# A change to a kernel

A Trainium2 kernel in Tile for eight cores. Each change is traced through the code before it is run; then its result is given, and at the end why.

## The inputs

From the reference program:

~~~python
kernel_name = 'mk_seq_postln_d2_jaxref_r8_374d21'
~~~

The reference program's inputs, by name, type and shape, before any split over the cores:

~~~text
L0_attn_x: bfloat16 [32, 256, 128]
L0_attn_W_qkv: bfloat16 [384, 128]
L0_attn_b_qkv: bfloat16 [384]
L0_attn_W_out: bfloat16 [128, 128]
L0_attn_b_out: bfloat16 [128]
L0_ffn_gate_w: bfloat16 [8, 128]
L0_ffn_w1: bfloat16 [8, 128, 128]
L0_ffn_b1: bfloat16 [8, 128]
L0_ffn_w2: bfloat16 [8, 128, 128]
L0_ffn_b2: bfloat16 [8, 128]
L0_ffn_w3: bfloat16 [8, 128, 128]
L0_ffn_b3: bfloat16 [8, 128]
L0_ffn_sw1: bfloat16 [128, 128]
L0_ffn_sb1: bfloat16 [128]
L0_ffn_sw2: bfloat16 [128, 128]
L0_ffn_sb2: bfloat16 [128]
L0_ffn_sw3: bfloat16 [128, 128]
L0_ffn_sb3: bfloat16 [128]
L1_attn_w_qkv: bfloat16 [128, 384]
L1_attn_b_qkv: bfloat16 [384]
L1_attn_w_out: bfloat16 [128, 128]
L1_attn_b_out: bfloat16 [128]
L1_attn_w_gate: bfloat16 [128, 128]
L1_attn_b_gate: bfloat16 [128]
L1_attn_pos_bias: bfloat16 [44, 16]
L1_ffn_gate_w: bfloat16 [8, 128]
L1_ffn_expert_w: bfloat16 [8, 128, 128]
~~~

## The kernel

This version passes the check below.

~~~python
import numpy as np
import ml_dtypes
import concourse.bass as bass
import concourse.tile as tile
from concourse import mybir
F32 = mybir.dt.float32
BF = mybir.dt.bfloat16
OP = mybir.AluOpType
ACTF = mybir.ActivationFunctionType
AX = mybir.AxisListType
EPS = 1e-5
SLOTS = [4, 3, 2, 1, 0, 8, 6, 16, 12, 32, 24, 64, 48, 128, 96, 192]
PAD = 192
def input_shard_spec():
    return {"L0_attn_x": (("core_a", "core_b", "hbm"), None, None)}
def _bf(a):
    return np.asarray(a, np.float32).astype(ml_dtypes.bfloat16)
def _host_consts():
    h = np.arange(16)
    slopes = 2.0 ** (-h / 2.0)
    i = np.arange(128)
    T = np.exp(-slopes[None, :, None] * np.abs(i[:, None, None] - i[None, None, :]))
    ident = np.eye(128)
    bones = np.zeros((128, 16))
    bones[np.arange(128), np.arange(128) // 8] = 1.0
    sel = np.zeros((128, 8, 128))
    for e in range(8):
        sel[e, e, :] = 1.0
    n = np.arange(256)
    lo, hi = n < 128, n >= 128
    pat = np.stack([np.where(hi, n - 128, 0), np.where(hi, 1, 0), np.where(lo, 128 - n, 0), np.where(lo, 1, 0)]).astype(np.float64)
    augq = np.zeros((4, 32, 256))
    augq[:, 8:12] = pat
    augq[:, 12:16] = pat
    augk = np.zeros((4, 4, 32, 256))
    r8 = np.sqrt(8.0)
    for g in range(4):
        for j in range(4):
            s = slopes[4 * g + j] * r8
            v = np.stack([np.where(lo, -s, 0), np.where(lo, -s * (128 - n), 0), np.where(hi, -s, 0), np.where(hi, -s * (n - 128), 0)])
            vh = _bf(v).astype(np.float64)
            vl = v - vh
            augk[g, j, 8:12] = vh
            augk[g, j, 12:16] = vl
    augq = augq.reshape(128, 256)
    augk = augk.transpose(1, 2, 0, 3).reshape(128, 1024)
    c = np.concatenate([ident, bones, sel.reshape(128, 1024), augq, augk], axis=1)
    return _bf(c), _bf(T.reshape(128, 2048)), np.eye(128, dtype=np.float32)
C_ID, C_BO, C_SEL, C_AQ, C_AK, C_END = 0, 128, 144, 1168, 1424, 2448
def kernel(tc, ins, outs):
    nc = tc.nc
    out = outs[0]
    hc, hT, hI = _host_consts()
    d_c = nc.inline_tensor(hc, name="kc_consts")
    d_T = nc.inline_tensor(hT, name="kc_alibi")
    d_I = nc.inline_tensor(hI, name="kc_ident")
    V, S, P, G = nc.vector, nc.scalar, nc.tensor, nc.gpsimd
    from contextlib import ExitStack
    st = ExitStack()
    with st:
        cp = st.enter_context(tc.sbuf_pool(name="const", bufs=1))
        wp = st.enter_context(tc.sbuf_pool(name="work", bufs=2))
        ps = st.enter_context(tc.psum_pool(name="ps", bufs=1))
        dp = st.enter_context(tc.tile_pool(name="dr", bufs=1, space=bass.MemoryType.DRAM))
        st.enter_context(tc.manual_schedule(engines={mybir.EngineType.Activation}))
        BUFS = {"mm": 2, "s2": 2, "o": 1, "y": 1}
        def bank(tag, shape, dt=F32):
            return ps.tile(shape, dt, tag=tag, bufs=BUFS[tag], name=tag)
        stA = cp.tile([128, 128], BF, name="stA")
        stB = cp.tile([128, 128], BF, name="stB")
        wqe = cp.tile([128, 2, 4, 4, 32], BF, name="wqe")
        V.memset(stA[:], 0.0)
        G.memset(wqe[:], 0.0)
        V.memset(stB[:], 0.0)
        x_sb = cp.tile([128, 8, 128], BF, name="x_sb")
        xv = ins["L0_attn_x"].rearrange("b (t p) c -> p (b t) c", p=128)
        cc_t = cp.tile([128, C_END], BF, name="cc_t")
        wq_sb = cp.tile([128, 3, 128], BF, name="wq_sb")
        bqkv = ins["L0_attn_b_qkv"]
        b1qkv = ins["L1_attn_b_qkv"]
        LD = nc.sync.dma_start
        LD(out=wq_sb[:], in_=ins["L0_attn_W_qkv"].rearrange("(k p) i -> p k i", p=128))
        S.dma_start(out=cc_t[:, 0:C_SEL], in_=d_c[:, 0:C_SEL])
        LD(out=x_sb[:, 0:4, :], in_=xv[:, 0:4, :])
        LD(out=stA[4:12, :].rearrange("g (j r) -> g j r", j=4)[:, :, 0:8], in_=bqkv[0:256].rearrange("(g j d) -> g j d", g=8, j=4))
        LD(out=stA[0:1, :], in_=ins["L0_attn_b_out"][:].unsqueeze(0))
        LD(out=stA[1:2, :], in_=bqkv[256:384].unsqueeze(0))
        S.dma_start(out=cc_t[:, C_AQ:C_END], in_=d_c[:, C_AQ:C_END])
        LD(out=cc_t[:, C_SEL:C_AQ], in_=d_c[:, C_SEL:C_AQ])
        T_sb = cp.tile([128, 16, 128], BF, name="T_sb")
        LD(out=T_sb[:, 0:4], in_=d_T[:, 0:512].rearrange("p (h n) -> p h n", h=4))
        LD(out=T_sb[:, 4:16], in_=d_T[:, 512:2048].rearrange("p (h n) -> p h n", h=12))
        LD(out=x_sb[:, 4:8, :], in_=xv[:, 4:8, :])
        wo_sb = cp.tile([128, 128], BF, name="wo_sb")
        LD(out=wo_sb[:], in_=ins["L0_attn_W_out"][:, :])
        LD(out=stA[2:3, :], in_=ins["L1_attn_b_out"][:].unsqueeze(0))
        LD(out=stA[3:4, :].rearrange("o (d h) -> o d h", d=8), in_=b1qkv[256:384].rearrange("(h d) -> d h", h=16).unsqueeze(0), allow_slow_non_contiguous=True)
        for nm, r, k in [("L0_ffn_b1", 0, 8), ("L0_ffn_sb1", 8, 1), ("L0_ffn_b3", 9, 8), ("L0_ffn_sb3", 17, 1), ("L0_ffn_gate_w", 18, 8), ("L1_ffn_gate_w", 26, 8)]:
            LD(out=stB[r:r + k, :], in_=ins[nm][:].unsqueeze(0) if k == 1 else ins[nm][:, :])
        LD(out=stB[34:36, :], in_=b1qkv[0:256].rearrange("(k c) -> k c", k=2))
        LD(out=stB[36:37, :].rearrange("o (d h) -> o d h", d=8), in_=ins["L1_attn_b_gate"][:].rearrange("(h d) -> d h", h=16).unsqueeze(0), allow_slow_non_contiguous=True)
        idf = cp.tile([128, 128], F32, name="idf")
        LD(out=idf[:], in_=d_I[:, :])
        w1_sb = cp.tile([128, 9, 128], BF, name="w1_sb")
        w3_sb = cp.tile([128, 9, 128], BF, name="w3_sb")
        w2_sb = cp.tile([128, 9, 128], BF, name="w2_sb")
        b2a = cp.tile([128, 128], BF, name="b2a")
        G.memset(b2a[:], 0.0)
        for t, a, b in ((w1_sb, "L0_ffn_w1", "L0_ffn_sw1"), (w3_sb, "L0_ffn_w3", "L0_ffn_sw3"), (w2_sb, "L0_ffn_w2", "L0_ffn_sw2")):
            LD(out=t[:, 8, :], in_=ins[b][:, :])
            LD(out=t[:, 0:8, :], in_=ins[a].rearrange("e d i -> d e i"))
        LD(out=b2a[0:8, :], in_=ins["L0_ffn_b2"][:, :])
        LD(out=b2a[8:9, :], in_=ins["L0_ffn_sb2"][:].unsqueeze(0))
        pbb = cp.tile([128, 44, 16], BF, name="pbb")
        LD(out=pbb[:].rearrange("p a h -> p (a h)"), in_=ins["L1_attn_pos_bias"].rearrange("a h -> (a h)").partition_broadcast(128))
        wqkv1 = cp.tile([128, 384], BF, name="wqkv1")
        LD(out=wqkv1[:], in_=ins["L1_attn_w_qkv"][:, :])
        wg1 = cp.tile([128, 128], BF, name="wg1")
        LD(out=wg1[:], in_=ins["L1_attn_w_gate"][:, :])
        wo1 = cp.tile([128, 128], BF, name="wo1")
        wov = ins["L1_attn_w_out"].rearrange("(h d) o -> d h o", h=16)
        for d in range(8):
            LD(out=wo1[16 * d:16 * d + 16, :], in_=wov[d])
        ew_sb = cp.tile([128, 8, 128], BF, name="ew_sb")
        LD(out=ew_sb[:], in_=ins["L1_ffn_expert_w"].rearrange("e d c -> d e c"))
        vpad = dp.tile([4, PAD + 256, 128], BF, name="vpad")
        cdr = dp.tile([2, 8, 512], BF, name="cdr")
        zt = cp.tile([96, 256], BF, name="zt")
        G.memset(zt[:], 0.0)
        for b in range(4):
            LD(out=vpad[b, 0:PAD, :].rearrange("(p r) c -> p (r c)", p=96), in_=zt[:])
        mhalf = cp.tile([128, 4], F32, name="mhalf")
        G.memset(mhalf[:], -0.5)
        ident = cc_t[:, C_ID:C_ID + 128]
        bones = cc_t[:, C_BO:C_BO + 16]
        augq = cc_t[:, C_AQ:C_AQ + 256]
        augk = cc_t[:, C_AK:C_AK + 1024].rearrange("p (g n) -> p g n", g=4)
        sel = cc_t[:, C_SEL:C_SEL + 1024].rearrange("p (e m) -> p e m", e=8)
        wvT = cp.tile([128, 128], BF, name="wvT")
        pw = bank("mm", [128, 3, 128], BF)
        for k in range(3):
            P.transpose(pw[:, k, :], wq_sb[:, k, :], ident)
        for k in range(2):
            V.tensor_copy(out=wqe[:, k, :, :, 0:8], in_=pw[:, k, :].rearrange("p (g j d) -> p g j d", g=4, j=4))
        S.copy(wvT[:], pw[:, 2, :])
        xT = cp.tile([128, 1024], BF, name="xT")
        def load_xT(hf):
            px = bank("mm", [128, 4, 128], BF)
            for t in range(4):
                P.transpose(px[:, t, :], x_sb[:, 4 * hf + t, :], ident)
            V.tensor_copy(out=xT[:, hf * 512:(hf + 1) * 512], in_=px[:].rearrange("p t c -> p (t c)"))
        load_xT(0)
        pst = bank("mm", [128, 128], BF)
        P.transpose(pst[:], stA[:], ident)
        colA = cp.tile([128, 16], F32, name="colA")
        S.copy(colA[:], pst[:, 0:16])
        def bias_mm(dst, row, start, stop=False, lo=0, hi=128):
            P.matmul(dst, lhsT=sel[:, row, :], rhs=stA[:, lo:hi], start=start, stop=stop, skip_group_check=True)
        colB = cp.tile([128, 40], F32, name="colB")
        bgh = cp.tile([128, 1], F32, name="bgh")
        woT = cp.tile([128, 128], BF, name="woT")
        def late_prep():
            p2 = bank("mm", [128, 128], BF)
            P.transpose(p2[:], stB[:], ident)
            V.tensor_copy(out=colB[:], in_=p2[:, 0:40])
            V.tensor_scalar(out=bgh[:], in0=colB[:, 36:37], scalar1=0.5, scalar2=None, op0=OP.mult)
            p3 = bank("mm", [128, 128], BF)
            P.transpose(p3[:], wo_sb[:], ident)
            V.tensor_copy(out=woT[:], in_=p3[:])
        q_e = cp.tile([128, 4, 4, 256], BF, name="q_e")
        k_e = cp.tile([128, 4, 4, 256], BF, name="k_e")
        va = cp.tile([128, 8, 16, 9], BF, name="va")
        G.memset(va[:, :, :, 8:9], 1.0)
        def proj_v(hf):
            t = 4 * hf
            pv = bank("mm", [128, 4, 128])
            for u in range(4):
                P.matmul(pv[:, u, :], lhsT=xT[:, (t + u) * 128:(t + u + 1) * 128], rhs=wvT[:], start=True, stop=False, skip_group_check=True)
                bias_mm(pv[:, u, :], 1, False, True)
            V.tensor_copy(out=va[:, t:t + 4, :, 0:8], in_=pv[:].rearrange("p t (h d) -> p t h d", h=16))
        def proj_qk(hf, g):
            for k, dst in ((0, q_e), (1, k_e)):
                pq = bank("mm", [128, 512])
                P.matmul(pq[:], lhsT=wqe[:, k, g, :, :].rearrange("p j r -> p (j r)"), rhs=xT[:, hf * 512:(hf + 1) * 512], start=True, stop=True)
                aug = augq if k == 0 else augk[:, g, :]
                V.scalar_tensor_tensor(
                    out=dst[:, g, 2 * hf:2 * hf + 2, :], in0=pq[:].rearrange("p (b n) -> p b n", b=2),
                    scalar=colA[:, 4 + 4 * k + g:5 + 4 * k + g], in1=aug.unsqueeze(1).to_broadcast([128, 2, 256]),
                    op0=OP.add, op1=OP.add)
        x1 = cp.tile([128, 8, 128], F32, name="x1")
        def layer_norm(z, dst, nt, eng):
            stt = wp.tile([128, nt, 6], F32, tag="bnst", name="bnst")
            mv = wp.tile([128, nt, 2], F32, tag="bnmv", name="bnmv")
            for t in range(nt):
                V.bn_stats(out=stt[:, t, :], in_=z[:, t, :])
            for t in range(nt):
                V.bn_aggr(out=mv[:, t, :], in_=stt[:, t, :])
            rs = wp.tile([128, nt], F32, tag="rs", name="rs")
            G.tensor_scalar(out=rs[:], in0=mv[:, :, 1], scalar1=EPS, scalar2=None, op0=OP.add)
            G.tensor_tensor(out=rs[:], in0=rs[:], in1=mhalf[:, 0:nt], op=OP.pow)
            if eng == "V":
                for t in range(nt):
                    V.tensor_scalar(out=dst[:, t, :], in0=z[:, t, :], scalar1=mv[:, t, 0:1], scalar2=rs[:, t:t + 1], op0=OP.subtract, op1=OP.mult)
            else:
                nm = wp.tile([128, nt], F32, tag="nm", name="nm")
                V.scalar_tensor_tensor(out=nm[:], in0=mv[:, :, 0], scalar=-1.0, in1=rs[:], op0=OP.mult, op1=OP.mult)
                for t in range(nt):
                    if eng == "S" or (eng == "SG" and t % 2 == 0):
                        S.activation(out=dst[:, t, :], in_=z[:, t, :], func=ACTF.Identity, scale=rs[:, t:t + 1], bias=nm[:, t:t + 1])
                    else:
                        G.tensor_scalar(out=dst[:, t, :], in0=z[:, t, :], scalar1=rs[:, t:t + 1], scalar2=nm[:, t:t + 1], op0=OP.mult, op1=OP.add)
        o_cur = [None]
        def attn0(b, g, pool_t=False):
            if g == 0:
                o_cur[0] = bank("o", [128, 2, 16, 9])
            o = o_cur[0]
            for pr in range(2):
                p = wp.tile([128, 2, 2, 2, 128], BF, tag="p", bufs=4, name="p")
                s = bank("s2", [128, 2, 2, 2, 128])
                for mb in range(2):
                    for k in range(2):
                        nb = mb if k == 0 else 1 - mb
                        for jj in range(2):
                            j = 2 * pr + jj
                            r = slice(32 * j, 32 * j + 16)
                            P.matmul(s[:, jj, mb, k, :], lhsT=k_e[r, g, b, mb * 128:(mb + 1) * 128], rhs=q_e[r, g, b, nb * 128:(nb + 1) * 128], start=True, stop=True, tile_position=(32 * j, 0))
                S.activation(out=p[:], in_=s[:], func=ACTF.Exp, scale=float(8 ** -0.5))
                h = 4 * g + 2 * pr
                eng = G if (pool_t and pr == 1) else V
                eng.tensor_tensor(out=p[:, :, :, 0, :], in0=p[:, :, :, 0, :], in1=T_sb[:, h:h + 2, :].unsqueeze(2).to_broadcast([128, 2, 2, 128]), op=OP.mult)
                for jj in range(2):
                    for nb in range(2):
                        for mb in range(2):
                            P.matmul(o[:, nb, h + jj, :], lhsT=p[:, jj, mb, 0 if mb == nb else 1, :], rhs=va[:, 2 * b + mb, h + jj, :], start=(mb == 0), stop=(mb == 1))
        def attn0_fin(b):
            o = o_cur[0]
            r = wp.tile([128, 2, 16], F32, tag="rec", name="rec")
            V.reciprocal(out=r[:], in_=o[:, :, :, 8])
            at = wp.tile([128, 2, 16, 8], BF, tag="at", name="at")
            V.tensor_tensor(out=at[:], in0=o[:, :, :, 0:8], in1=r[:].unsqueeze(3).to_broadcast([128, 2, 16, 8]), op=OP.mult)
            pt = bank("mm", [128, 2, 128], BF)
            for t in range(2):
                P.transpose(pt[:, t, :], at[:, t].rearrange("p h d -> p (h d)"), ident)
            aT = wp.tile([128, 2, 128], BF, tag="aT", name="aT")
            V.tensor_copy(out=aT[:], in_=pt[:])
            py = bank("mm", [128, 2, 128])
            for t in range(2):
                P.matmul(py[:, t, :], lhsT=aT[:, t, :], rhs=woT[:], start=True, stop=False, skip_group_check=True)
                bias_mm(py[:, t, :], 0, False)
                P.matmul(py[:, t, :], lhsT=ident, rhs=x_sb[:, 2 * b + t, :], start=False, stop=True, skip_group_check=True)
            layer_norm(py[:], x1[:, 2 * b:2 * b + 2, :], 2, "V")
        gT = [colB[:, 18:26], colB[:, 26:34]]
        cTs = [[cp.tile([128 if l == 0 else 8, 512], BF, name=f"cT{l}{h}") for h in range(2)] for l in range(2)]
        def prep_cT():
            for h in range(2):
                G.memset(cTs[0][h][:], 0.0)
                G.memset(cTs[0][h][0:9, :], 1.0)
        def xpose32(src, nm):
            px = bank("mm", [128, 4, 128])
            for t in range(4):
                P.transpose(px[:, t, :], src[:, t, :], idf[:])
            t32 = wp.tile([128, 512], F32, tag="t32", bufs=1, name="t32")
            S.copy(t32[:], px[:].rearrange("p t c -> p (t c)"))
            tb = wp.tile([128, 512], BF, tag=nm, name=nm)
            V.tensor_copy(out=tb[:], in_=t32[:])
            return t32, tb
        def router(l, hf, t32):
            pl = bank("mm", [128, 4, 8])
            for t in range(4):
                P.matmul(pl[:, t, :], lhsT=t32[:, t * 128:(t + 1) * 128], rhs=gT[l], start=True, stop=True)
            lg = wp.tile([128, 4, 8], F32, tag="lg", name="lg")
            V.tensor_copy(out=lg[:], in_=pl[:])
            m8 = wp.tile([128, 4, 8], F32, tag="m8", name="m8")
            for t in range(4):
                V.max(out=m8[:, t, :], in_=lg[:, t, :])
            ex = wp.tile([128, 4, 8], F32, tag="ex", name="ex")
            V.tensor_tensor(out=ex[:], in0=lg[:], in1=m8[:, :, 0:1].to_broadcast([128, 4, 8]), op=OP.subtract)
            S.activation(out=ex[:], in_=ex[:], func=ACTF.Exp)
            mk = wp.tile([128, 4, 8], F32, tag="mk", name="mk")
            V.tensor_tensor(out=mk[:], in0=lg[:], in1=m8[:, :, 1:2].to_broadcast([128, 4, 8]), op=OP.is_ge)
            em = wp.tile([128, 4, 8], F32, tag="em", name="em")
            V.tensor_tensor(out=em[:], in0=ex[:], in1=mk[:], op=OP.mult)
            sm = wp.tile([128, 4], F32, tag="sm", name="sm")
            V.tensor_reduce(out=sm[:], in_=(ex if l == 0 else em)[:], axis=AX.X, op=OP.add)
            V.reciprocal(out=sm[:], in_=sm[:])
            c = wp.tile([128, 4, 8], BF, tag="c", name="c")
            V.tensor_tensor(out=c[:], in0=em[:], in1=sm[:].unsqueeze(2).to_broadcast([128, 4, 8]), op=OP.mult)
            pc = bank("mm", [8, 4, 128], BF)
            for t in range(4):
                P.transpose(pc[:, t, :], c[:, t, :], ident)
            cT = cTs[l][hf]
            V.tensor_copy(out=cT[0:8, :], in_=pc[:].rearrange("p t c -> p (t c)"))
            cB = wp.tile([128, 8, 512], BF, tag="cB", bufs=2, name="cB")
            if l == 0:
                nc.sync.dma_start(out=cdr[hf, :, :], in_=cT[0:8, :])
                nc.sync.dma_start(out=cB[:], in_=cdr[hf].partition_broadcast(128))
            else:
                for q in range(4):
                    pb = bank("s2", [128, 2, 512])
                    for u in range(2):
                        P.matmul(pb[:, u, :], lhsT=sel[0:8, 2 * q + u, :], rhs=cT[0:8, :], start=True, stop=True)
                    S.copy(cB[:, 2 * q:2 * q + 2, :], pb[:])
            return cT, cB
        x2 = cp.tile([128, 8, 128], F32, name="x2")
        F0 = [None, None]
        def ffn0_pre(hf):
            t32, xb1 = xpose32(x1[:, 4 * hf:4 * hf + 4, :], "xb1")
            F0[hf] = (xb1,) + router(0, hf, t32)
        def ffn0(hf, npool=2):
            xb1, cT, cB = F0[hf]
            y = bank("y", [128, 4, 128])
            for t in range(4):
                P.matmul(y[:, t, :], lhsT=cT[:, t * 128:(t + 1) * 128], rhs=b2a[:], start=(t == 0), stop=False, skip_group_check=True)
            order = [8] + list(range(8))
            for i, e in enumerate(order):
                h1 = bank("mm", [128, 512])
                P.matmul(h1[:], lhsT=w1_sb[:, e, :], rhs=xb1[:], start=True, stop=True)
                sl = wp.tile([128, 512], BF, tag="sl", bufs=4, name="sl")
                S.activation(out=sl[:], in_=h1[:], func=ACTF.Silu, bias=colB[:, e:e + 1])
                h3 = bank("mm", [128, 512])
                P.matmul(h3[:], lhsT=w3_sb[:, e, :], rhs=xb1[:], start=True, stop=True)
                gg = wp.tile([128, 512], BF, tag="gg", bufs=4, name="gg")
                V.scalar_tensor_tensor(out=gg[:], in0=h3[:], scalar=colB[:, 9 + e:10 + e], in1=sl[:], op0=OP.add, op1=OP.mult)
                if e < 8:
                    (G if i % 3 == 1 else V).tensor_tensor(out=gg[:], in0=gg[:], in1=cB[:, e, :], op=OP.mult)
                for t in range(4):
                    P.matmul(y[:, t, :], lhsT=gg[:, t * 128:(t + 1) * 128], rhs=w2_sb[:, e, :], start=False, stop=(i == 8), skip_group_check=True)
            z = wp.tile([128, 4, 128], F32, tag="z", bufs=1, name="z")
            V.tensor_tensor(out=z[:], in0=y[:], in1=x1[:, 4 * hf:4 * hf + 4, :], op=OP.add)
            layer_norm(z[:], x2[:, 4 * hf:4 * hf + 4, :], 4, "SG")
        Mb = cp.tile([128, 17, 16], BF, name="Mb")
        Wb = cp.tile([128, 17, 16], BF, name="Wb")
        wgp = cp.tile([128, 8, 16], BF, name="wgp")
        wvp = cp.tile([128, 8, 16], BF, name="wvp")
        wo1h = cp.tile([128, 128], BF, name="wo1h")
        ewT = cp.tile([128, 8, 128], BF, name="ewT")
        def l1_prep():
            G.tensor_copy(out=wgp[:], in_=wg1[:].rearrange("p (h d) -> p d h", h=16))
            G.tensor_copy(out=wvp[:], in_=wqkv1[:, 256:384].rearrange("p (h d) -> p d h", h=16))
            G.tensor_scalar(out=wo1h[:], in0=wo1[:], scalar1=0.5, scalar2=None, op0=OP.mult)
            for q in range(2):
                pe = bank("mm", [128, 4, 128], BF)
                for e in range(4):
                    P.transpose(pe[:, e, :], ew_sb[:, 4 * q + e, :], ident)
                S.copy(ewT[:, 4 * q:4 * q + 4, :], pe[:])
            pv_, tmp = pbb[:], cp.tile([128, 17, 16], F32, name="ptmp")
            wf = cp.tile([128, 17, 16], F32, name="wf")
            df = cp.tile([128, 44, 16], F32, name="df")
            one = [(slice(3, 4), slice(1, 2)), (slice(1, 2), slice(3, 4)), (slice(6, 15, 2), slice(7, 24, 4)), (slice(15, 16), slice(27, 28))]
            two = [(slice(2, 3), slice(5, 6), slice(2, 3)), (slice(0, 1), slice(9, 10), slice(6, 7)), (slice(5, 14, 2), slice(13, 30, 4), slice(10, 27, 4))]
            zt2 = cp.tile([128, 2, 16], F32, name="zt2")
            def far(a):
                return a[:, 32:44, :].rearrange("p (j u) h -> p h j u", u=4)[:, :, :, 1:4]
            def fold(src, dst, op):
                for s_, t_ in one:
                    G.tensor_copy(out=dst[:, s_, :], in_=src[:, t_, :])
                for s_, t_, u_ in two:
                    V.tensor_tensor(out=dst[:, s_, :], in0=src[:, t_, :], in1=src[:, u_, :], op=op)
                V.tensor_reduce(out=dst[:, 4, :], in_=src.rearrange("p (j u) h -> p h j u", u=4)[:, :, :, 0], axis=AX.X, op=op)
                V.tensor_reduce(out=zt2[:, 0, :], in_=far(src), axis=AX.XY, op=op)
                V.tensor_reduce(out=zt2[:, 1, :], in_=src[:, 30:32, :].rearrange("p i h -> p h i"), axis=AX.X, op=op)
                V.tensor_tensor(out=dst[:, 16, :], in0=zt2[:, 0, :], in1=zt2[:, 1, :], op=op)
            fold(pv_, tmp[:], OP.max)
            G.memset(df[:], 0.0)
            for s_, t_, u_ in two:
                for w_ in (t_, u_):
                    G.tensor_tensor(out=df[:, w_, :], in0=pv_[:, w_, :], in1=tmp[:, s_, :], op=OP.subtract)
            G.tensor_tensor(out=df[:, 0:41:4, :], in0=pv_[:, 0:41:4, :], in1=tmp[:, 4:5, :].to_broadcast([128, 11, 16]), op=OP.subtract)
            G.tensor_tensor(out=df[:, 30:32, :], in0=pv_[:, 30:32, :], in1=tmp[:, 16:17, :].to_broadcast([128, 2, 16]), op=OP.subtract)
            for j in range(3):
                sl3 = slice(33 + 4 * j, 36 + 4 * j)
                G.tensor_tensor(out=df[:, sl3, :], in0=pv_[:, sl3, :], in1=tmp[:, 16:17, :].to_broadcast([128, 3, 16]), op=OP.subtract)
            S.activation(out=df[:], in_=df[:], func=ACTF.Exp)
            fold(df[:], wf[:], OP.add)
            G.tensor_copy(out=Mb[:], in_=tmp[:])
            G.tensor_copy(out=Wb[:], in_=wf[:])
        x3 = cp.tile([128, 8, 128], F32, name="x3")
        kp = [cp.tile([128, 2, PAD + 256], BF, name=f"kp{i}") for i in range(2)]
        for i in range(2):
            G.memset(kp[i][:, :, 0:PAD], 0.0)
        A1 = [None, None]
        def attn1_pre(hf):
            px = bank("mm", [128, 4, 128])
            for t in range(4):
                P.transpose(px[:, t, :], x2[:, 4 * hf + t, :], idf[:])
            x2T = wp.tile([128, 512], BF, tag="x2T", name="x2T")
            S.copy(x2T[:], px[:].rearrange("p t c -> p (t c)"))
            pv = bank("mm", [128, 4, 128])
            for t in range(4):
                P.matmul(pv[:, t, :], lhsT=x2T[:, t * 128:(t + 1) * 128], rhs=wvp[:].rearrange("p d h -> p (d h)"), start=True, stop=False, skip_group_check=True)
                bias_mm(pv[:, t, :], 3, False, True)
            v1 = wp.tile([128, 4, 128], BF, tag="v1", name="v1")
            S.copy(v1[:], pv[:])
            vs = [wp.tile([128, 16, 128], BF, tag="vs", bufs=6, name="vs") for _ in range(4)]
            for i in range(2):
                b = 2 * hf + i
                nc.sync.dma_start(out=vpad[b, PAD:PAD + 256, :].rearrange("(t p) c -> p t c", p=128), in_=v1[:, 2 * i:2 * i + 2, :])
            for i in range(2):
                b = 2 * hf + i
                for t in range(2):
                    r0 = PAD + t * 128
                    nc.sync.dma_start(out=vs[2 * i + t][:, 0:5, :], in_=bass.AP(tensor=vpad[:].tensor, offset=vpad[b, r0 - 4, :].offset, ap=[[128, 128], [1, 640]]))
                    for sl_ in range(5, 15, 2):
                        a_, b_ = SLOTS[sl_], SLOTS[sl_ + 1]
                        src = bass.AP(tensor=vpad[:].tensor, offset=vpad[b, r0 - a_, :].offset, ap=[[128, 128], [(a_ - b_) * 128, 2], [1, 128]])
                        nc.sync.dma_start(out=vs[2 * i + t][:, sl_:sl_ + 2, :], in_=src)
                    nc.sync.dma_start(out=vs[2 * i + t][:, 15, :], in_=vpad[b, r0 - 192:r0 - 64, :])
            pq = bank("mm", [128, 512])
            P.matmul(pq[:], lhsT=wqkv1[:, 0:128], rhs=x2T[:], start=True, stop=True)
            q1 = wp.tile([128, 2, 256], BF, tag="q1", name="q1")
            V.tensor_scalar(out=q1[:].rearrange("p b n -> p (b n)"), in0=pq[:], scalar1=colB[:, 34:35], scalar2=float(8 ** -0.5), op0=OP.add, op1=OP.mult)
            pk = bank("mm", [128, 512])
            P.matmul(pk[:], lhsT=wqkv1[:, 128:256], rhs=x2T[:], start=True, stop=True)
            S.activation(out=kp[hf][:, :, PAD:], in_=pk[:].rearrange("p (b n) -> p b n", b=2), func=ACTF.Identity, bias=colB[:, 35:36])
            pg = bank("mm", [128, 512])
            P.matmul(pg[:], lhsT=wgp[:].rearrange("p d h -> p (d h)"), rhs=x2T[:], start=True, stop=True)
            tg = wp.tile([128, 512], BF, tag="tg", name="tg")
            S.activation(out=tg[:], in_=pg[:], func=ACTF.Tanh, scale=0.5, bias=bgh[:])
            prod = wp.tile([128, 16, 2, 256], BF, tag="prod", bufs=1, name="prod")
            kt = kp[hf]
            def pr_mul(eng, s_, n):
                step = 0 if n == 1 else SLOTS[s_] - SLOTS[s_ + 1]
                w = PAD + 256
                k_ap = bass.AP(tensor=kt[:].tensor, offset=kt[:, :, PAD - SLOTS[s_]:].offset, ap=[kt[:].ap[0], [step, n], [w, 2], [1, 256]])
                eng.tensor_tensor(out=prod[:, s_:s_ + n], in0=q1[:].unsqueeze(1).to_broadcast([128, n, 2, 256]), in1=k_ap, op=OP.mult)
            pr_mul(G, 13, 2)
            pr_mul(V, 0, 5)
            for s_ in (5, 7, 9, 11):
                pr_mul(V, s_, 2)
            pr_mul(V, 15, 1)
            A1[hf] = (vs, prod, tg)
        def attn1(hf):
            T4 = slice(4 * hf, 4 * hf + 4)
            vs, prod, tg = A1[hf]
            gat = bank("y", [128, 4, 128])
            for i in range(2):
                sc = bank("s2", [128, 2, 512])
                scv = sc[:, :, 0:272].rearrange("p t (o h) -> p t o h", o=17)
                for t in range(2):
                    P.matmul(sc[:, t, 0:272], lhsT=ident, rhs=Mb[:].rearrange("p o h -> p (o h)"), start=True, stop=False, skip_group_check=True)
                    for s_ in range(16):
                        P.matmul(sc[:, t, s_ * 16:s_ * 16 + 16], lhsT=prod[:, s_, i, t * 128:(t + 1) * 128], rhs=bones, start=False, stop=False, skip_group_check=True)
                nmx = wp.tile([128, 2, 16], BF, tag="nmx", name="nmx")
                V.tensor_reduce(out=nmx[:], in_=scv.rearrange("p t o h -> p t h o"), axis=AX.X, op=OP.max, negate=True)
                for t in range(2):
                    P.matmul(sc[:, t, 0:272], lhsT=ident, rhs=nmx[:, t:t + 1, :].to_broadcast([128, 17, 16]), start=False, stop=True, skip_group_check=True)
                e1 = wp.tile([128, 2, 17, 16], BF, tag="e1", name="e1")
                S.activation(out=e1[:], in_=scv, func=ACTF.Exp)
                V.tensor_tensor(out=e1[:], in0=e1[:], in1=Wb[:].unsqueeze(1).to_broadcast([128, 2, 17, 16]), op=OP.mult)
                sm = wp.tile([128, 2, 16], F32, tag="asm", name="asm")
                V.tensor_reduce(out=sm[:], in_=e1[:].rearrange("p t o h -> p t h o"), axis=AX.X, op=OP.add)
                rc = wp.tile([128, 2, 16], BF, tag="arc", name="arc")
                with nc.allow_low_precision(reason="bf16 probabilities"):
                    V.reciprocal(out=rc[:], in_=sm[:])
                V.tensor_tensor(out=e1[:, :, 0:16, :], in0=e1[:, :, 0:16, :], in1=rc[:].unsqueeze(2).to_broadcast([128, 2, 16, 16]), op=OP.mult)
                for t in range(2):
                    u = 2 * i + t
                    pvt = wp.tile([128, 16, 8, 16], BF, tag="pvt", bufs=2, name="pvt")
                    V.tensor_tensor(out=pvt[:], in0=vs[u][:].rearrange("p o (d h) -> p o d h", d=8), in1=e1[:, t, 0:16, :].unsqueeze(2).to_broadcast([128, 16, 8, 16]), op=OP.mult)
                    for s_ in range(16):
                        P.matmul(gat[:, u, :], lhsT=pvt[:, s_].rearrange("p d h -> p (d h)"), rhs=ident, start=(s_ == 0), stop=(s_ == 15))
            gd = wp.tile([128, 512], BF, tag="gd", name="gd")
            V.scalar_tensor_tensor(out=gd[:], in0=tg[:], scalar=1.0, in1=gat[:].rearrange("p t c -> p (t c)"), op0=OP.add, op1=OP.mult)
            py = bank("mm", [128, 4, 128])
            for t in range(4):
                P.matmul(py[:, t, :], lhsT=gd[:, t * 128:(t + 1) * 128], rhs=wo1h[:], start=True, stop=False, skip_group_check=True)
                bias_mm(py[:, t, :], 2, False, True)
            z = wp.tile([128, 4, 128], F32, tag="z", bufs=1, name="z")
            V.tensor_tensor(out=z[:], in0=py[:], in1=x2[:, T4, :], op=OP.add)
            layer_norm(z[:], x3[:, T4, :], 4, "SG")
        every = cp.tile([128, 2, 8, 512], BF, name="every")
        def ffn1(hf):
            T4 = slice(4 * hf, 4 * hf + 4)
            t32, x3T = xpose32(x3[:, T4, :], "x3T")
            cT, cB = router(1, hf, t32)
            y = bank("y", [128, 4, 128])
            xs = wp.tile([128, 8, 512], BF, tag="xs", bufs=1, name="xs")
            for q in range(4):
                if q == 3:
                    for e in (6, 7):
                        G.tensor_tensor(out=xs[:, e], in0=x3T[:], in1=cB[:, e], op=OP.mult)
                else:
                    V.tensor_tensor(out=xs[:, 2 * q:2 * q + 2], in0=x3T[:].unsqueeze(1).to_broadcast([128, 2, 512]), in1=cB[:, 2 * q:2 * q + 2], op=OP.mult)
            for e in range(8):
                for t in range(4):
                    P.matmul(y[:, t, :], lhsT=xs[:, e, t * 128:(t + 1) * 128], rhs=ewT[:, e, :], start=(e == 0 and t == 0), stop=(e == 7), skip_group_check=True)
            z = wp.tile([128, 4, 128], F32, tag="z", bufs=1, name="z")
            V.tensor_tensor(out=z[:], in0=y[:], in1=x3[:, T4, :], op=OP.add)
            of = wp.tile([128, 4, 128], BF, tag="of", name="of")
            layer_norm(z[:], of, 4, "SG")
            with tc.collective(replica_groups=[list(range(8))], shared_outs=[every[:, hf]], sems=1) as cc:
                (recv,) = cc.sems
                cc.remote_dma_broadcast_einops(every[:, hf], of[:].rearrange("p t c -> p (t c)"), remote_sem=recv, repeat="R p f -> S p R f")
                cc.wait_inc(recv, 16, acquire=[every[:, hf]])
            ov = out.rearrange("(r hf b) (t p) c -> hf p r b t c", r=8, hf=2, p=128)
            for r in range(8):
                nc.sync.dma_start(out=ov[hf, :, r], in_=every[:, hf, r, :].rearrange("p (b t c) -> p b t c", b=2, t=2))
        proj_qk(0, 0)
        proj_v(0)
        attn0(0, 0)
        for g in range(1, 4):
            proj_qk(0, g)
            attn0(0, g)
        late_prep()
        load_xT(1)
        attn0_fin(0)
        attn0(1, 0, True)
        proj_v(1)
        for g in range(4):
            proj_qk(1, g)
            if g:
                attn0(1, g, True)
        prep_cT()
        attn0_fin(1)
        attn0(2, 0, True)
        attn0(2, 1, True)
        ffn0_pre(0)
        attn0(2, 2, True)
        attn0(2, 3, True)
        attn0_fin(2)
        ffn0(0)
        for g in range(4):
            attn0(3, g, True)
        attn0_fin(3)
        l1_prep()
        ffn0_pre(1)
        attn1_pre(0)
        attn1(0)
        ffn0(1)
        ffn1(0)
        attn1_pre(1)
        attn1(1)
        ffn1(1)
~~~

## The check

Each version is built for the chip and then run in the instruction-level simulator with its race detector on. The run must end, and the outputs must be finite and agree with the reference within bounds. A version can fail by a data race, a semaphore race, a deadlock, NaN or inf, wrong values, a read of memory that it has not written, or a refusal by the build. The simulator fills memory that was never written with NaN and refuses most reads of bytes that still belong to an earlier tile. Tile gives a tile its slot at its first write; tiles of one tag take their slots in the order in which the code first writes them, while other ready work may be reordered; a deadlock over slots is found when the kernel is built.

## Change 1, to the kernel above

~~~diff
--- before.py
+++ after.py
@@ -63,12 +63,14 @@
         ps = st.enter_context(tc.psum_pool(name="ps", bufs=1))
         dp = st.enter_context(tc.tile_pool(name="dr", bufs=1, space=bass.MemoryType.DRAM))
         st.enter_context(tc.manual_schedule(engines={mybir.EngineType.Activation}))
-        BUFS = {"mm": 2, "s2": 2, "o": 1, "y": 1}
+        BUFS = {"mm": 2, "s2": 2, "o": 2}
         def bank(tag, shape, dt=F32):
             return ps.tile(shape, dt, tag=tag, bufs=BUFS[tag], name=tag)
         stA = cp.tile([128, 128], BF, name="stA")
         stB = cp.tile([128, 128], BF, name="stB")
         wqe = cp.tile([128, 2, 4, 4, 32], BF, name="wqe")
+        stE = cp.tile([128, 128], BF, name="stE")
+        V.memset(stE[:], 0.0)
         V.memset(stA[:], 0.0)
         G.memset(wqe[:], 0.0)
         V.memset(stB[:], 0.0)
@@ -82,10 +84,11 @@
         LD(out=wq_sb[:], in_=ins["L0_attn_W_qkv"].rearrange("(k p) i -> p k i", p=128))
         S.dma_start(out=cc_t[:, 0:C_SEL], in_=d_c[:, 0:C_SEL])
         LD(out=x_sb[:, 0:4, :], in_=xv[:, 0:4, :])
-        LD(out=stA[4:12, :].rearrange("g (j r) -> g j r", j=4)[:, :, 0:8], in_=bqkv[0:256].rearrange("(g j d) -> g j d", g=8, j=4))
+        LD(out=stE[0:8, :].rearrange("g (j r) -> g j r", j=4)[:, :, 0:8], in_=bqkv[0:256].rearrange("(g j d) -> g j d", g=8, j=4))
         LD(out=stA[0:1, :], in_=ins["L0_attn_b_out"][:].unsqueeze(0))
         LD(out=stA[1:2, :], in_=bqkv[256:384].unsqueeze(0))
-        S.dma_start(out=cc_t[:, C_AQ:C_END], in_=d_c[:, C_AQ:C_END])
+        S.dma_start(out=cc_t[:, C_AQ:C_AK + 256], in_=d_c[:, C_AQ:C_AK + 256])
+        S.dma_start(out=cc_t[:, C_AK + 256:C_END], in_=d_c[:, C_AK + 256:C_END])
         LD(out=cc_t[:, C_SEL:C_AQ], in_=d_c[:, C_SEL:C_AQ])
         T_sb = cp.tile([128, 16, 128], BF, name="T_sb")
         LD(out=T_sb[:, 0:4], in_=d_T[:, 0:512].rearrange("p (h n) -> p h n", h=4))
@@ -131,6 +134,8 @@
             LD(out=vpad[b, 0:PAD, :].rearrange("(p r) c -> p (r c)", p=96), in_=zt[:])
         mhalf = cp.tile([128, 4], F32, name="mhalf")
         G.memset(mhalf[:], -0.5)
+        ebase = cp.tile([128, 1, 1], F32, name="ebase")
+        G.memset(ebase[:], float(np.e))
         ident = cc_t[:, C_ID:C_ID + 128]
         bones = cc_t[:, C_BO:C_BO + 16]
         augq = cc_t[:, C_AQ:C_AQ + 256]
@@ -151,7 +156,7 @@
             V.tensor_copy(out=xT[:, hf * 512:(hf + 1) * 512], in_=px[:].rearrange("p t c -> p (t c)"))
         load_xT(0)
         pst = bank("mm", [128, 128], BF)
-        P.transpose(pst[:], stA[:], ident)
+        P.transpose(pst[:], stE[:], ident)
         colA = cp.tile([128, 16], F32, name="colA")
         S.copy(colA[:], pst[:, 0:16])
         def bias_mm(dst, row, start, stop=False, lo=0, hi=128):
@@ -185,7 +190,7 @@
                 aug = augq if k == 0 else augk[:, g, :]
                 V.scalar_tensor_tensor(
                     out=dst[:, g, 2 * hf:2 * hf + 2, :], in0=pq[:].rearrange("p (b n) -> p b n", b=2),
-                    scalar=colA[:, 4 + 4 * k + g:5 + 4 * k + g], in1=aug.unsqueeze(1).to_broadcast([128, 2, 256]),
+                    scalar=colA[:, 4 * k + g:4 * k + g + 1], in1=aug.unsqueeze(1).to_broadcast([128, 2, 256]),
                     op0=OP.add, op1=OP.add)
         x1 = cp.tile([128, 8, 128], F32, name="x1")
         def layer_norm(z, dst, nt, eng):
@@ -209,11 +214,11 @@
                         S.activation(out=dst[:, t, :], in_=z[:, t, :], func=ACTF.Identity, scale=rs[:, t:t + 1], bias=nm[:, t:t + 1])
                     else:
                         G.tensor_scalar(out=dst[:, t, :], in0=z[:, t, :], scalar1=rs[:, t:t + 1], scalar2=nm[:, t:t + 1], op0=OP.mult, op1=OP.add)
-        o_cur = [None]
+        o_cur = [None] * 4
         def attn0(b, g, pool_t=False):
             if g == 0:
-                o_cur[0] = bank("o", [128, 2, 16, 9])
-            o = o_cur[0]
+                o_cur[b] = bank("o", [128, 2, 16, 9])
+            o = o_cur[b]
             for pr in range(2):
                 p = wp.tile([128, 2, 2, 2, 128], BF, tag="p", bufs=4, name="p")
                 s = bank("s2", [128, 2, 2, 2, 128])
@@ -233,7 +238,7 @@
                         for mb in range(2):
                             P.matmul(o[:, nb, h + jj, :], lhsT=p[:, jj, mb, 0 if mb == nb else 1, :], rhs=va[:, 2 * b + mb, h + jj, :], start=(mb == 0), stop=(mb == 1))
         def attn0_fin(b):
-            o = o_cur[0]
+            o = o_cur[b]
             r = wp.tile([128, 2, 16], F32, tag="rec", name="rec")
             V.reciprocal(out=r[:], in_=o[:, :, :, 8])
             at = wp.tile([128, 2, 16, 8], BF, tag="at", name="at")
@@ -275,7 +280,7 @@
                 V.max(out=m8[:, t, :], in_=lg[:, t, :])
             ex = wp.tile([128, 4, 8], F32, tag="ex", name="ex")
             V.tensor_tensor(out=ex[:], in0=lg[:], in1=m8[:, :, 0:1].to_broadcast([128, 4, 8]), op=OP.subtract)
-            S.activation(out=ex[:], in_=ex[:], func=ACTF.Exp)
+            G.tensor_tensor(out=ex[:], in0=ebase[:].to_broadcast([128, 4, 8]), in1=ex[:], op=OP.pow)
             mk = wp.tile([128, 4, 8], F32, tag="mk", name="mk")
             V.tensor_tensor(out=mk[:], in0=lg[:], in1=m8[:, :, 1:2].to_broadcast([128, 4, 8]), op=OP.is_ge)
             em = wp.tile([128, 4, 8], F32, tag="em", name="em")
@@ -303,31 +308,37 @@
             return cT, cB
         x2 = cp.tile([128, 8, 128], F32, name="x2")
         F0 = [None, None]
+        Y0 = [None, None]
         def ffn0_pre(hf):
             t32, xb1 = xpose32(x1[:, 4 * hf:4 * hf + 4, :], "xb1")
             F0[hf] = (xb1,) + router(0, hf, t32)
-        def ffn0(hf, npool=2):
+        def ffn0(hf, lo, hi):
             xb1, cT, cB = F0[hf]
-            y = bank("y", [128, 4, 128])
-            for t in range(4):
-                P.matmul(y[:, t, :], lhsT=cT[:, t * 128:(t + 1) * 128], rhs=b2a[:], start=(t == 0), stop=False, skip_group_check=True)
+            if lo == 0:
+                Y0[hf] = bank("o", [128, 4, 128])
+            y = Y0[hf]
             order = [8] + list(range(8))
-            for i, e in enumerate(order):
-                h1 = bank("mm", [128, 512])
-                P.matmul(h1[:], lhsT=w1_sb[:, e, :], rhs=xb1[:], start=True, stop=True)
+            for i in range(lo, hi):
+                e = order[i]
+                hh = bank("s2", [128, 2, 512])
+                P.matmul(hh[:, 0], lhsT=w1_sb[:, e, :], rhs=xb1[:], start=True, stop=True)
+                P.matmul(hh[:, 1], lhsT=w3_sb[:, e, :], rhs=xb1[:], start=True, stop=True)
                 sl = wp.tile([128, 512], BF, tag="sl", bufs=4, name="sl")
-                S.activation(out=sl[:], in_=h1[:], func=ACTF.Silu, bias=colB[:, e:e + 1])
-                h3 = bank("mm", [128, 512])
-                P.matmul(h3[:], lhsT=w3_sb[:, e, :], rhs=xb1[:], start=True, stop=True)
+                S.activation(out=sl[:], in_=hh[:, 0], func=ACTF.Silu, bias=colB[:, e:e + 1])
                 gg = wp.tile([128, 512], BF, tag="gg", bufs=4, name="gg")
-                V.scalar_tensor_tensor(out=gg[:], in0=h3[:], scalar=colB[:, 9 + e:10 + e], in1=sl[:], op0=OP.add, op1=OP.mult)
+                V.scalar_tensor_tensor(out=gg[:], in0=hh[:, 1], scalar=colB[:, 9 + e:10 + e], in1=sl[:], op0=OP.add, op1=OP.mult)
                 if e < 8:
-                    (G if i % 3 == 1 else V).tensor_tensor(out=gg[:], in0=gg[:], in1=cB[:, e, :], op=OP.mult)
+                    (G if i in (1, 3, 5, 7) else V).tensor_tensor(out=gg[:], in0=gg[:], in1=cB[:, e, :], op=OP.mult)
                 for t in range(4):
-                    P.matmul(y[:, t, :], lhsT=gg[:, t * 128:(t + 1) * 128], rhs=w2_sb[:, e, :], start=False, stop=(i == 8), skip_group_check=True)
-            z = wp.tile([128, 4, 128], F32, tag="z", bufs=1, name="z")
-            V.tensor_tensor(out=z[:], in0=y[:], in1=x1[:, 4 * hf:4 * hf + 4, :], op=OP.add)
-            layer_norm(z[:], x2[:, 4 * hf:4 * hf + 4, :], 4, "SG")
+                    P.matmul(y[:, t, :], lhsT=gg[:, t * 128:(t + 1) * 128], rhs=w2_sb[:, e, :], start=(i == 0 and t == 0), stop=False, skip_group_check=True)
+                if i == 1:
+                    for t in range(4):
+                        P.matmul(y[:, t, :], lhsT=cT[:, t * 128:(t + 1) * 128], rhs=b2a[:], start=False, stop=False, skip_group_check=True)
+                if i == 3:
+                    for t in range(4):
+                        P.matmul(y[:, t, :], lhsT=idf[:], rhs=x1[:, 4 * hf + t, :], start=False, stop=False, skip_group_check=True)
+        def ffn0_ln(hf):
+            layer_norm(Y0[hf][:], x2[:, 4 * hf:4 * hf + 4, :], 4, "S")
         Mb = cp.tile([128, 17, 16], BF, name="Mb")
         Wb = cp.tile([128, 17, 16], BF, name="Wb")
         wgp = cp.tile([128, 8, 16], BF, name="wgp")
@@ -379,6 +390,7 @@
         for i in range(2):
             G.memset(kp[i][:, :, 0:PAD], 0.0)
         A1 = [None, None]
+        GA = [None, None]
         def attn1_pre(hf):
             px = bank("mm", [128, 4, 128])
             for t in range(4):
@@ -412,6 +424,9 @@
             pk = bank("mm", [128, 512])
             P.matmul(pk[:], lhsT=wqkv1[:, 128:256], rhs=x2T[:], start=True, stop=True)
             S.activation(out=kp[hf][:, :, PAD:], in_=pk[:].rearrange("p (b n) -> p b n", b=2), func=ACTF.Identity, bias=colB[:, 35:36])
+            A1[hf] = (vs, x2T, q1)
+        def attn1_prod(hf):
+            vs, x2T, q1 = A1[hf]
             pg = bank("mm", [128, 512])
             P.matmul(pg[:], lhsT=wgp[:].rearrange("p d h -> p (d h)"), rhs=x2T[:], start=True, stop=True)
             tg = wp.tile([128, 512], BF, tag="tg", name="tg")
@@ -429,11 +444,12 @@
                 pr_mul(V, s_, 2)
             pr_mul(V, 15, 1)
             A1[hf] = (vs, prod, tg)
-        def attn1(hf):
-            T4 = slice(4 * hf, 4 * hf + 4)
+        def attn1(hf, i):
             vs, prod, tg = A1[hf]
-            gat = bank("y", [128, 4, 128])
-            for i in range(2):
+            if i == 0:
+                GA[hf] = bank("o", [128, 4, 128])
+            gat = GA[hf]
+            if True:
                 sc = bank("s2", [128, 2, 512])
                 scv = sc[:, :, 0:272].rearrange("p t (o h) -> p t o h", o=17)
                 for t in range(2):
@@ -447,11 +463,12 @@
                 e1 = wp.tile([128, 2, 17, 16], BF, tag="e1", name="e1")
                 S.activation(out=e1[:], in_=scv, func=ACTF.Exp)
                 V.tensor_tensor(out=e1[:], in0=e1[:], in1=Wb[:].unsqueeze(1).to_broadcast([128, 2, 17, 16]), op=OP.mult)
-                sm = wp.tile([128, 2, 16], F32, tag="asm", name="asm")
-                V.tensor_reduce(out=sm[:], in_=e1[:].rearrange("p t o h -> p t h o"), axis=AX.X, op=OP.add)
+                for t in range(2):
+                    for s_ in range(17):
+                        P.matmul(sc[:, t, 272:288], lhsT=ident, rhs=e1[:, t, s_, :], start=False, stop=(s_ == 16), skip_group_check=True)
                 rc = wp.tile([128, 2, 16], BF, tag="arc", name="arc")
                 with nc.allow_low_precision(reason="bf16 probabilities"):
-                    V.reciprocal(out=rc[:], in_=sm[:])
+                    V.reciprocal(out=rc[:], in_=sc[:, :, 272:288])
                 V.tensor_tensor(out=e1[:, :, 0:16, :], in0=e1[:, :, 0:16, :], in1=rc[:].unsqueeze(2).to_broadcast([128, 2, 16, 16]), op=OP.mult)
                 for t in range(2):
                     u = 2 * i + t
@@ -459,21 +476,23 @@
                     V.tensor_tensor(out=pvt[:], in0=vs[u][:].rearrange("p o (d h) -> p o d h", d=8), in1=e1[:, t, 0:16, :].unsqueeze(2).to_broadcast([128, 16, 8, 16]), op=OP.mult)
                     for s_ in range(16):
                         P.matmul(gat[:, u, :], lhsT=pvt[:, s_].rearrange("p d h -> p (d h)"), rhs=ident, start=(s_ == 0), stop=(s_ == 15))
+        def attn1_fin(hf):
+            T4 = slice(4 * hf, 4 * hf + 4)
+            tg, gat = A1[hf][2], GA[hf]
             gd = wp.tile([128, 512], BF, tag="gd", name="gd")
             V.scalar_tensor_tensor(out=gd[:], in0=tg[:], scalar=1.0, in1=gat[:].rearrange("p t c -> p (t c)"), op0=OP.add, op1=OP.mult)
             py = bank("mm", [128, 4, 128])
             for t in range(4):
                 P.matmul(py[:, t, :], lhsT=gd[:, t * 128:(t + 1) * 128], rhs=wo1h[:], start=True, stop=False, skip_group_check=True)
-                bias_mm(py[:, t, :], 2, False, True)
-            z = wp.tile([128, 4, 128], F32, tag="z", bufs=1, name="z")
-            V.tensor_tensor(out=z[:], in0=py[:], in1=x2[:, T4, :], op=OP.add)
-            layer_norm(z[:], x3[:, T4, :], 4, "SG")
+                bias_mm(py[:, t, :], 2, False)
+                P.matmul(py[:, t, :], lhsT=idf[:], rhs=x2[:, 4 * hf + t, :], start=False, stop=True, skip_group_check=True)
+            layer_norm(py[:], x3[:, T4, :], 4, "S")
         every = cp.tile([128, 2, 8, 512], BF, name="every")
         def ffn1(hf):
             T4 = slice(4 * hf, 4 * hf + 4)
             t32, x3T = xpose32(x3[:, T4, :], "x3T")
             cT, cB = router(1, hf, t32)
-            y = bank("y", [128, 4, 128])
+            y = bank("o", [128, 4, 128])
             xs = wp.tile([128, 8, 512], BF, tag="xs", bufs=1, name="xs")
             for q in range(4):
                 if q == 3:
@@ -481,53 +500,60 @@
                         G.tensor_tensor(out=xs[:, e], in0=x3T[:], in1=cB[:, e], op=OP.mult)
                 else:
                     V.tensor_tensor(out=xs[:, 2 * q:2 * q + 2], in0=x3T[:].unsqueeze(1).to_broadcast([128, 2, 512]), in1=cB[:, 2 * q:2 * q + 2], op=OP.mult)
+            for t in range(4):
+                P.matmul(y[:, t, :], lhsT=t32[:, t:512:4], rhs=idf[:], start=(t == 0), stop=False, skip_group_check=True)
             for e in range(8):
                 for t in range(4):
-                    P.matmul(y[:, t, :], lhsT=xs[:, e, t * 128:(t + 1) * 128], rhs=ewT[:, e, :], start=(e == 0 and t == 0), stop=(e == 7), skip_group_check=True)
-            z = wp.tile([128, 4, 128], F32, tag="z", bufs=1, name="z")
-            V.tensor_tensor(out=z[:], in0=y[:], in1=x3[:, T4, :], op=OP.add)
+                    P.matmul(y[:, t, :], lhsT=xs[:, e, t:512:4], rhs=ewT[:, e, :], start=False, stop=(e == 7), skip_group_check=True)
             of = wp.tile([128, 4, 128], BF, tag="of", name="of")
-            layer_norm(z[:], of, 4, "SG")
+            layer_norm(y[:], of, 4, "S")
             with tc.collective(replica_groups=[list(range(8))], shared_outs=[every[:, hf]], sems=1) as cc:
                 (recv,) = cc.sems
                 cc.remote_dma_broadcast_einops(every[:, hf], of[:].rearrange("p t c -> p (t c)"), remote_sem=recv, repeat="R p f -> S p R f")
                 cc.wait_inc(recv, 16, acquire=[every[:, hf]])
-            ov = out.rearrange("(r hf b) (t p) c -> hf p r b t c", r=8, hf=2, p=128)
+            ov = out.rearrange("(r hf b) n c -> hf r (b n c)", r=8, hf=2)
             for r in range(8):
-                nc.sync.dma_start(out=ov[hf, :, r], in_=every[:, hf, r, :].rearrange("p (b t c) -> p b t c", b=2, t=2))
-        proj_qk(0, 0)
-        proj_v(0)
-        attn0(0, 0)
-        for g in range(1, 4):
+                nc.sync.dma_start(out=ov[hf, r].rearrange("(p f) -> p f", p=128), in_=every[:, hf, r, :])
+        for g in range(4):
             proj_qk(0, g)
+            if g == 0:
+                proj_v(0)
             attn0(0, g)
-        late_prep()
-        load_xT(1)
-        attn0_fin(0)
-        attn0(1, 0, True)
-        proj_v(1)
+            attn0(1, g, g > 0)
+            if g == 2:
+                late_prep()
+                prep_cT()
+                load_xT(1)
         for g in range(4):
             proj_qk(1, g)
-            if g:
-                attn0(1, g, True)
-        prep_cT()
-        attn0_fin(1)
-        attn0(2, 0, True)
-        attn0(2, 1, True)
-        ffn0_pre(0)
-        attn0(2, 2, True)
-        attn0(2, 3, True)
+            if g == 0:
+                proj_v(1)
+                attn0_fin(0)
+                attn0_fin(1)
+            attn0(2, g, True)
+            attn0(3, g, True)
+            if g == 1:
+                l1_prep()
+                ffn0_pre(0)
         attn0_fin(2)
-        ffn0(0)
-        for g in range(4):
-            attn0(3, g, True)
         attn0_fin(3)
-        l1_prep()
+        ffn0(0, 0, 4)
         ffn0_pre(1)
+        ffn0(0, 4, 9)
+        ffn0(1, 0, 3)
+        ffn0_ln(0)
+        ffn0(1, 3, 6)
         attn1_pre(0)
-        attn1(0)
-        ffn0(1)
+        ffn0(1, 6, 9)
+        attn1_prod(0)
+        ffn0_ln(1)
+        attn1(0, 0)
+        attn1_pre(1)
+        attn1(0, 1)
+        attn1_prod(1)
+        attn1_fin(0)
+        attn1(1, 0)
         ffn1(0)
-        attn1_pre(1)
-        attn1(1)
+        attn1(1, 1)
+        attn1_fin(1)
         ffn1(1)
~~~

### Trace

1. Hunks in order.
 - `BUFS`: tag `y` is dropped and `o` has 2 slots. `stE` is new, with a V memset.
 - The q/k bias load moves from `stA[4:12]` to `stE[0:8]`. The `cc_t` load is split at `C_AK + 256`.
 - `ebase` [128,1,1] is new. `pst` transposes `stE`, and the `colA` index becomes `4*k+g`.
 - `o_cur` is kept per batch. The router Exp becomes a GpSimd `pow`.
 - `ffn0` is split into ranges: one `s2` tile `hh`, y in tag `o`, b2 and x1 added by matmul, and the norm reading PSUM.
 - `attn1_pre` is split to give `attn1_prod`. `attn1(hf, i)` sums e1 on TensorE into `sc[:, :, 272:288]`. `attn1_fin` adds x2 by fp32 matmul.
 - `ffn1` takes tokens with stride 4, adds the residual from `t32`, and has a new output view. The driver order is new.

2. PSUM space. `mm` tiles reach [128,4,128] fp32, 2 KiB, so two slots take 2 banks. `s2` tiles are 1024 fp32, 4 KiB, so two slots take 4 banks. `o` holds 288 fp32 (1152 B) or 512 fp32 (2 KiB), so two slots take 2 banks. The sum is 8 of 8. In SBUF, `stE` and `ebase` are small and `z` (2 KiB) is gone.

3. Bias move. `stE` is zeroed and rows 0..7 come from `bqkv[0:256]` with g=8. Column g' of the transpose is row g'. For k=0,g=0 the scalar is column 0, for k=1,g=0 column 4, for k=1,g=3 column 7, which are the old 4, 8 and 11 less 4. Rows 0..3 of `stA`, which `bias_mm` selects, keep their loads, and the rest is zeroed. The split load covers C_AQ to C_AK+256 to C_END with no gap.

4. Tag `o`: can a first write wait on a release that comes later? The code order is o0, o1, o2, o3, Y0[0], Y0[1], GA[0], GA[1], y(0), y(1).
 - o0 and o1 take both slots in the first loop. `attn0_fin(0)` and `attn0_fin(1)` stand before `attn0(2, 0)`, so o2 and o3 find slots.
 - Fins 2 and 3 precede Y0[0] and Y0[1]. `ffn0_ln(0)` precedes `attn1(0, 0)`, so GA[0] has a slot. `ffn0_ln(1)` precedes GA[1].
 - y(0) needs GA[0] released: `attn1_fin(0)` comes before `ffn1(0)`. y(1) finds a released slot.
 Every release precedes its need, so no cycle forms.

5. Other rotating tags. `vs` has 6 slots and takes 4 per `attn1_pre`. At `attn1_pre(1)` two are free, and `attn1(0, 0)` with u=0,1 has used vs[0] and vs[1], giving the other two. That is exactly enough. `prod` has one slot; `attn1_prod(1)` follows `attn1(0, 1)`, its last reader. `t32` has one slot and its last reader in `ffn1(0)` precedes `ffn1(1)`. `cB` has 2: the third is written in `ffn1(0)`, after all of `ffn0(0, ...)`. `xb1`, `x2T`, `q1` and `tg` are each used twice over 2 slots. The Activation queue, fixed in code order, therefore meets only waits on earlier code.

6. Producers before readers in the new order. `attn0(1, g)` reads batch 1 of `q_e`, written by `proj_qk(0, g)`, and `va` tiles 2 and 3 from `proj_v(0)`. `late_prep` at g=2 supplies `woT` and `colB` before the fins and routers. `prep_cT` precedes `ffn0_pre(0)`, which needs x1 tiles 0..3 from fins 0 and 1. `load_xT(1)` precedes `proj_qk(1, 0)`; `proj_v(1)` precedes `attn0(2, 0)`. `attn1_pre(0)` reads x2 after `ffn0_ln(0)`, `attn1_pre(1)` after `ffn0_ln(1)`. `A1[hf]` is (vs, x2T, q1), then (vs, prod, tg), and index 2 in `attn1_fin` is `tg`.

7. Does the y group in `ffn0` start properly? Only i=0,t=0 has `start`. The Trainium skill's PSUM page states that first_mm clears the bits of the whole 2 KiB bank, so t=1..3 overwrite at i=0 and accumulate later. The b2 rows at i=1 and x1 at i=3 then add. No matmul carries `stop`; the same page says last_mm has no observable effect, and the printed passing `sc` is also read by V in mid-group. `idf.T @ x1` is x1, both operands fp32. b2 uses cT rows 0..8, with row 8 equal to 1 and rows 9 up zero against zeroed `b2a`. The sums match the old formula.

8. Sum in `sc[:, t, 272:288]`: is it stale, or NaN? The Mb matmul with `start=True` clears bank t wholly. Columns 272..287 then have clear bits, so s_=0 overwrites and s_=1..16 add: 17 terms, as the old reduce over o=17. 288 × 4 = 1152 B lies within the bank. The matmuls read e1 after Exp and the Wb product, so ScalarE's read of the same bank is over. The reciprocal waits on the matmuls, and e1 is overwritten only after it. The bf16 result keeps its `allow_low_precision`.

9. Engine legality. With `"S"`, `layer_norm` normalizes through ScalarE only; GpSimd touches only `rs` and `mv`, in SBUF, so the rule that GpSimd cannot reach PSUM holds. In `hh`, ScalarE reads half 0 and V half 1, two banks. `pow` on GpSimd takes SBUF operands; base e to a non-positive exponent gives at most 1, with `ebase` memset early.

10. Does the output order survive? `t32[:, t:512:4]` picks columns t, t+4, ..., so y[p,t] is local token 4p+t; p=0,t=0 is token 0, p=64,t=0 is token 256 (the second batch's first), p=127,t=3 is token 511. `xs` uses the same stride. Per partition, (t c) is 512 contiguous values, flat p·512 + t·128 + c = (4p+t)·128 + c. The view `(b n c)` has 2·256·128 = 65536 = 128·512 elements, and `(p f)` matches. Residual x3 comes transposed from `t32`, so `t32.T @ I` is exact in position.

11. `attn1_fin`: each t runs gd·wo1h (start), bias row 2, then x2 with stop. The next t's start clears bits only, leaving finished data intact. `gat` likewise holds u=0,1 while `attn1(0, 1)` starts u=2.

12. Weighing. No fault was met. The riskiest new access is the sum into `sc[:, t, 272:288]` without its own start, closed by the whole-bank clear of the Mb matmul. Next is `vs` at six slots, closed by `attn1(0, 0)` preceding `attn1_pre(1)`. The forecast is a pass.

Verdict before the run: it passes the check (chance of passing: 86 in 100).

### Result

The version passed the check.

## Why change 1 passed

A near version read memory that it had not written, or went out of bounds:

~~~text
concourse.bass_interp.WorkerFailure: Worker process crashed during simulation: 1 (exit code 1), 2 (exit code 1), 3 (exit code 1), 4 (exit code 1), 5 (exit code 1), 6 (exit code 1), 7 (exit code 1), 8 (exit code 1)
Worker 1 raised RuntimeError: Attempt to read data for sbuf tensor va_211 (id: 36) accessed memory that's partially uninitialized
(The other workers' errors are in this exception's `raised`, and on stderr.)
~~~

From that version to this one:

~~~diff
--- before.py
+++ after.py
@@ -517,7 +517,7 @@
         for g in range(4):
             proj_qk(0, g)
-            attn0(0, g)
             if g == 0:
                 proj_v(0)
+            attn0(0, g)
             attn0(1, g, g > 0)
             if g == 2:
~~~

The place to check is `va`. Its columns 0:8 are written only by `proj_v(hf)`, through `va[:, t:t + 4, :, 0:8]`; before that only `G.memset(va[:, :, :, 8:9], 1.0)` touches it. `attn0(0, 0)` reads all nine columns as `rhs=va[:, 2 * b + mb, h + jj, :]`, tiles 0 and 1.

In this version the first trip of the loop runs `proj_qk(0, 0)`, then `proj_v(0)` under `if g == 0:`, then `attn0(0, g)`. The write to tiles 0..3 therefore stands before every read by batches 0 and 1. Likewise `proj_v(1)` precedes `attn0(2, 0)`. The kernel before the change also called `proj_v(0)` before `attn0(0, 0)`.

The near version differs only in calling `attn0(0, g)` before that `if`. Its message names `va_211` and "partially uninitialized", which fits: column 8 written, 0:8 not. The message names no instruction; the reader is likely the `o` matmul of `attn0(0, 0)`.

The rule comes from the code and the message: Tile orders conflicting accesses by code order, so a read placed before its only producer gets no wait on it, and here, for a matmul's read of `va`, the simulator refuses the unwritten bytes.

On a chip. No chip run of this version is shown, and a pass in the simulator leaves that open.

The trace in hindsight. The forecast was right. Step 6 decides it: it pairs readers with producers in the new driver order and gives `va` tiles 2 and 3 to `proj_v(0)`. It does not say that `proj_v(0)` stands before `attn0(0, 0)`, which reads tiles 0 and 1, the very order the near version breaks.

Step 9 is false in "GpSimd touches only `rs` and `mv`": the `pow` also reads `mhalf[:, 0:nt]`, which lies in SBUF, so its finding stands.

The other counts agree with the code: 8 PSUM banks, 17 terms, 1152 bytes, six `vs` slots, 65536 elements. The result settles, in the simulator, the whole-bank clear behind columns 272:288 and, when the kernel is built, the slot order of `o` and `vs`.

To carry over. When a change reorders calls in a Tile driver loop, check for the first trip that each tile's producer stands before its first reader in code order, including tiles of which only a part was memset earlier.
